# A change to a kernel

A Trainium2 kernel in raw Bass. Each change is traced through the code before it is run; then its result is given, and at the end why.

## The inputs

From the reference program:

~~~python
kernel_name = 'mk_macaron_d1_jaxref_r8_198225'
_drawn_inputs = setup_inputs
def setup_inputs(seed: int=0):
    np.random.seed(seed)
    _w = jnp.asarray
    def _L0_attn_setup():
        import jax, jax.numpy as jnp
        import numpy as np
        EMBED = 128
        HEADS = 16
        HEAD_DIM = EMBED // HEADS
        key = jax.random.key(seed)
        k1, k2, k3, k4, k5 = jax.random.split(key, 5)
        scale = 1.0 / np.sqrt(EMBED)
        return {'x': jax.random.normal(k1, (4, 256, EMBED), dtype=jnp.float32), 'qkv_w': jax.random.uniform(k2, (3 * EMBED, EMBED), minval=-scale, maxval=scale, dtype=jnp.float32), 'qkv_b': jax.random.uniform(k3, (3 * EMBED,), minval=-scale, maxval=scale, dtype=jnp.float32), 'out_w': jax.random.uniform(k4, (EMBED, EMBED), minval=-scale, maxval=scale, dtype=jnp.float32), 'out_b': jax.random.uniform(k5, (EMBED,), minval=-scale, maxval=scale, dtype=jnp.float32)}
    _L0_attn_in = _L0_attn_setup()
    def _L0_ffn_setup():
        import jax, jax.numpy as jnp
        import numpy as np
        DIM = 128
        HIDDEN = 384
        SCALE = 1.0 / 127.0
        def _dequant(w_int, dtype):
            return w_int.astype(dtype) * jnp.asarray(SCALE, dtype)
        key = jax.random.key(seed)
        k_x, k_g, k_u, k_d = jax.random.split(key, 4)
        x = jax.random.normal(k_x, (4, 256, DIM), dtype=jnp.float32)
        w_gate = jax.random.randint(k_g, (HIDDEN, DIM), -127, 128, dtype=jnp.int32)
        w_up = jax.random.randint(k_u, (HIDDEN, DIM), -127, 128, dtype=jnp.int32)
        w_down = jax.random.randint(k_d, (DIM, HIDDEN), -127, 128, dtype=jnp.int32)
        return {'x': x, 'w_gate': w_gate, 'w_up': w_up, 'w_down': w_down}
    _L0_ffn_in = _L0_ffn_setup()
    _d = {'L0_attn_x': _L0_attn_in['x'], 'L0_attn_qkv_w': _L0_attn_in['qkv_w'], 'L0_attn_qkv_b': _L0_attn_in['qkv_b'], 'L0_attn_out_w': _L0_attn_in['out_w'], 'L0_attn_out_b': _L0_attn_in['out_b'], 'L0_ffn_w_gate': _L0_ffn_in['w_gate'], 'L0_ffn_w_up': _L0_ffn_in['w_up'], 'L0_ffn_w_down': _L0_ffn_in['w_down']}
    _x0 = _d['L0_attn_x']
    _d['L0_attn_x'] = jax.random.normal(jax.random.fold_in(jax.random.key(seed), 1), (4, 1024, 128), dtype=_x0.dtype)
    del _x0
    return _d
def setup_inputs(seed=0):
    import zlib
    import numpy as np
    out = dict(_drawn_inputs(seed))
    spreads = {}
    factors = {'L0_attn_qkv_w': 8.0, 'L0_attn_qkv_b': 8.0, 'L0_attn_out_w': 8.0, 'L0_attn_out_b': 64.0}
    for name, (base, spread) in spreads.items():
        noise = np.random.default_rng([zlib.crc32(name.encode()), seed]).standard_normal(out[name].shape)
        drawn = base * np.exp(spread * noise) if base else spread * noise
        out[name] = jnp.asarray(drawn.astype(out[name].dtype))
    for name, factor in factors.items():
        out[name] = (out[name] * factor).astype(out[name].dtype)
    return out
~~~

## The kernel

This version passes the check below. Parts that the changes do not touch are left out, as marked.

~~~python
from contextlib import ExitStack
import concourse.bass as bass
from concourse import mybir
ALU = mybir.AluOpType
ACT = mybir.ActivationFunctionType
AX = mybir.AxisListType
F32 = mybir.dt.float32
BF16 = mybir.dt.bfloat16
I32 = mybir.dt.int32
P = 128
BATCH, SEQ, DIM = 4, 1024, 128
HEADS = 16
DH = DIM // HEADS
HID = 384
SCALE_INT8 = 1.0 / 127.0
SCALE_QK = float(DH) ** -0.5
EPS = 1e-5
ROWS = BATCH * SEQ
TILES = ROWS // P
BLK = 512
BT = BLK // P
NBLK = ROWS // BLK
CH = HID // P
HP = HEADS // 2
PAIRS = BATCH * HP
UQ = 512
KT = SEQ // P
STEPS = KT // 2
PARTS = 3
QK_ROWS = PARTS * PARTS * DH
# ... lines 31 to 45 stand in the diff
    for p in range(head):
        step(p, p % NBUF, p // NBUF)
    with eng.Fori(0, turns) as i:
        for k in range(head, head + NBUF):
# ... lines 50 to 56 stand in the diff
        def psum(name, shape):
# ... lines 58 to 65 stand in the diff
        rstd = sb("rstd", [P, TILES], F32)
        ln_a = sb("ln_a", [P, TILES], F32)
        ln_b = sb("ln_b", [P, TILES], F32)
# ... lines 69 to 75 stand in the diff
        w_up = sb("w_up", [P, HID], F32)
        w_down = sb("w_down", [P, CH, DIM], F32)
# ... lines 78 to 84 stand in the diff
        silu = sb("silu", [P, CH, BLK], F32)
        hid = sb("hid", [P, 2, CH, BLK], F32)
        parts = sb("parts", [P, 2, 2, PARTS, BLK], BF16)
        resid = sb("resid", [P, 2, 2, BLK], F32)
        v_all = sb("v_all", [P, PAIRS, KT, 2 * DH], F32)
        v_stage = sb("v_stage", [P, NBUF, KT, 2, VW], F32)
        q_stack = sb("q_stack", [P, NBUF, 2, SEQ], BF16)
        k_stack = sb("k_stack", [P, NBUF, 2, SEQ], BF16)
# ... lines 93 to 97 left out
        m_rows = sb("m_rows", [2 * PARTS * BT, 2, P], BF16)
# ... lines 99 to 101 left out
        att_stage = sb("att_stage", [P, 2, BT, DIM], F32)
        attT = sb("attT", [P, 2, BLK], F32)
        ps_a = [psum(f"ps_a{h}", [P, 2, 512]) for h in range(2)]
        ps_b = [psum(f"ps_b{h}", [P, 512]) for h in range(2)]
        ps_o = psum("ps_o", [P, 512])
        ps_m = psum("ps_m", [P, 512])
        gate_bank = [ps_a[0][:, 0, :], ps_a[1][:, 0, :], ps_b[0][:, :]]
        up_bank = [ps_a[0][:, 1, :], ps_a[1][:, 1, :], ps_b[1][:, :]]
        q_bank = [ps_a[0][:, 0, :], ps_a[0][:, 1, :]]
        k_bank = [ps_a[1][:, 0, :], ps_a[1][:, 1, :]]
# ... lines 112 to 119 stand in the diff
        stats_done = sem("stats_done")
# ... lines 121 to 127 stand in the diff
        gate_done = sem("gate_done")
        up_done = sem("up_done")
        silu_done = sem("silu_done")
        hid_done = sem("hid_done")
        down_done = sem("down_done")
        res_done = sem("res_done")
# ... lines 134 to 140 stand in the diff
        k_mid_done = sem("k_mid_done")
        q_low_done = sem("q_low_done")
        k_low_done = sem("k_low_done")
        stored = [sem(f"stored{i}") for i in range(2)]
        qk_loaded = [sem(f"qk_loaded{i}") for i in range(NBUF)]
# ... lines 146 to 150 left out
        misc_ready = sem("misc_ready")
        misc_read = sem("misc_read")
        m_rows_ready = sem("m_rows_ready")
        m_loaded = [sem(f"m_loaded{i}") for i in range(2)]
        s_ready = sem("s_ready")
        exp_done = sem("exp_done")
# ... lines 157 to 163 stand in the diff
        attT_copied = sem("attT_copied")
        proj_done = sem("proj_done")
        proj_added = sem("proj_added")
        out_stored = sem("out_stored")
        block = ctx.enter_context(nc.Block())
        @block.sync
# ... lines 170 to 195 stand in the diff
                    dst = q_stack[QK_ROWS:ALL_ROWS, c, h, half * UQ:(half + 1) * UQ]
# ... lines 197 to 204 stand in the diff
                if not (isinstance(p, int) and p == PAIRS - 1):
                    load_max(2 * p + 2, 0, (c + 1) % NBUF)
                if not (isinstance(p, int) and p + NBUF >= PAIRS):
                    sp.wait_ge(s_ready, 4 * STEPS * 2 * (p + 1))
                    load_stacks(p + NBUF, c)
            run_pairs(sp, pair, 1)
            out_t = out.rearrange("(t p) d -> p t d", p=P)
            def write(n, par, b):
                sp.wait_ge(res_done, NBLK + n + 1)
                sp.dma_start(out_t[:, bass.ds(BT * n, BT), :],
                             x[:, bass.ds(BT * n, BT), :]).then_inc(out_stored, 16)
            run_blocks(sp, write)
            sp.wait_ge(out_stored, 16 * NBLK)
        @block.gpsimd
        def _(pool):
            pool.memset(ident[:], 0.0).then_inc(split_chain, 1)
# ... lines 221 to 231 left out
            pool.memset(k_stack[:], 1.0).then_inc(zeroed, 1)
            def split_block(n, par, b):
                pool.wait_ge(resid_done, 2 * n + 2)
                pool.tensor_tensor(parts[:, par, 1, 1, :], resid[:, par, 1, :],
                                   zero[:, :].broadcast_to((P, BLK)), ALU.add).then_inc(k_mid_done, 1)
                pool.wait_ge(k_mid_done, n + 1)
                pool.tensor_tensor(parts[:, par, 1, 2, :], resid[:, par, 1, :], parts[:, par, 1, 1, :],
                                   ALU.subtract).then_inc(k_low_done, 1)
            pool.wait_ge(zeroed, 1)
            run_blocks(pool, split_block)
            def stage_v(p, c):
                if past(p - NBUF + 1):
                    pool.wait_ge(pv_done, 2 * STEPS * (p - NBUF + 1))
                pool.tensor_tensor(v_stage[:, c, :, :, 0:DH],
                                   v_all[:, bass.ds(p, 1), :, :].rearrange("p o k (h d) -> p (o k) h d", h=2),
                                   zero[:, :].unsqueeze(2).unsqueeze(3).broadcast_to((P, KT, 2, DH)),
                                   ALU.add).then_inc(v_staged, 1)
            def split_max(v, half):
                m, hi, mid, low = (nmax[:, half], m_parts[:, half, :, 0, :], m_parts[:, half, :, 1, :],
                                   m_parts[:, half, :, 2, :])
                pool.wait_ge(max_done, 2 * BT * (v + 1))
                if past(v - 1):
                    pool.wait_ge(misc_ready, v - 1)
                z = zero[:, :].unsqueeze(2).broadcast_to((P, 2, BT))
                pool.tensor_tensor(hi, m, z, ALU.add).then_inc(split_chain, 1)
                pool.wait_ge(split_chain, 3 * v + 4)
                pool.tensor_tensor(m_res[:], m, hi, ALU.subtract).then_inc(split_chain, 1)
                pool.wait_ge(split_chain, 3 * v + 5)
# ... lines 260 to 266 stand in the diff
                last = isinstance(p, int) and p == PAIRS - 1
                if not last:
                    stage_v(p + 1, (c + 1) % NBUF)
                split_max(2 * p + 1, 1)
# ... lines 271 to 316 stand in the diff
                for t, bank, done in ((0, q_bank[par], q_done), (1, k_bank[par], k_done)):
                    act.wait_ge(done, n + 1)
                    act.activation(parts[:, par, t, 0, :], bank, ACT.Identity,
# ... lines 320 to 328 stand in the diff
                        act.wait_ge(s_ready, 4 * g + i + 1)
                        if i == 0 and past(g - 1):
                            act.wait_ge(pv_done, g - 1)
                        act.activation(probs[:, s % 2, i, :], ps_b[i % 2][:, :], ACT.Exp,
                                       scale=SCALE_QK).then_inc(exp_done, 1)
                        if s == 0 and i == 2 and past(u):
                            copy_o(u - 1)
            def copy_o(u):
# ... lines 337 to 349 stand in the diff
                    act.wait_ge(attT_done, n - 1)
                act.copy(att_stage[:, par, :, :].rearrange("p t (hp e) -> p t hp e", hp=HP),
# ... lines 352 to 392 stand in the diff
                ins.then_inc(xn_ready, 1)
            def block_stats(n):
                for j in range(BT):
                    t = BT * n + j
                    ins = dve.bn_stats(stats[:, bass.ds(t, 1), :].rearrange("p o s -> p (o s)"),
                                       x[:, bass.ds(t, 1), :].rearrange("p o d -> p (o d)"))
                return ins
            def ffn(f0, l0, with_stats):
                def residual(n):
                    f = f0 + n
                    rows = x[:, bass.ds(BT * n, BT), :].rearrange("p t d -> p (t d)")
                    dve.wait_ge(down_done, f + 1)
                    dve.scalar_tensor_tensor(rows, ps_o[:, :], 0.5, rows, ALU.mult, ALU.add).then_inc(res_done, 1)
                    if with_stats:
                        dve.wait_ge(res_done, f + 1)
# ... lines 408 to 415 stand in the diff
                        dve.tensor_tensor(hid[:, par, c, :], up_bank[c], silu[:, c, :],
# ... lines 417 to 438 stand in the diff
                        dve.wait_ge(k_low_done, n - 1)
# ... lines 440 to 456 stand in the diff
                    dve.wait_ge(m_split, v - 1)
                for h in range(2):
# ... lines 459 to 534 stand in the diff
                    f = f0 + n
                    free = CH * f + c + 1 - CH
                    if c == 0:
                        pe.wait_ge(xT_copied, l0 + n + 1)
                    if past(free):
# ... lines 540 to 546 left out
                def down(n, par):
                    f = f0 + n
                    pe.wait_ge(hid_done, CH * (f + 1))
                    if past(f):
                        pe.wait_ge(res_done, f)
                    for j in range(BT):
                        for c in range(CH):
                            mm = pe.matmul(ps_o[:, j * P:(j + 1) * P], hid[:, par, c, j * P:(j + 1) * P],
                                           w_down[:, c, :], start=(c == 0), stop=(c == CH - 1))
                    mm.then_inc(down_done, 1)
                def step(n, par, b):
                    hidden(n, par, 0)
# ... lines 559 to 573 stand in the diff
                    pe.wait_ge(resid_done, 2 * (n - 1))
                pe.matmul(q_bank[par], w_qkv[:, 0:DIM], xT[:, par, :], start=True, stop=True).then_inc(q_done, 1)
# ... lines 576 to 590 stand in the diff
                index = 2 * BT * v + 2 * s + h
                if kh == 0 and past(index - 1):
                    pe.wait_ge(max_done, index - 1)
                mm = pe.matmul(ps_a[h][:, kh, :], q_stack[0:QK_ROWS, c, h, q0:q0 + P],
                               k_stack[0:QK_ROWS, c, h, kh * 512:(kh + 1) * 512], start=True, stop=True)
                if kh == 1:
                    mm.then_inc(a_ready, 1)
# ... lines 598 to 605 left out
            def pv(u, p, c, s, k):
# ... lines 607 to 618 left out
                if k == 1:
                    mm.then_inc(pv_done, 1)
            def shared_round(r, v, v_half, w):
                if past(r):
                    pe.wait_ge(misc_read, r)
                if w is not None:
                    pe.wait_ge(o_copied, w + 1)
                    for b in range(2):
                        mm = pe.transpose(ps_m[:, b * P:(b + 1) * P], o_sb[:, b * P:(b + 1) * P], ident[:, :])
                if v is not None:
# ... lines 629 to 635 stand in the diff
                    pe.wait_ge(qk_loaded[0], 16 * LOADS)
                for s in range(STEPS):
                    if v == 1 and s == 2:
                        shared_round(0, 0, 0, None)
# ... lines 640 to 642 left out
            def pair(p, c, turn):
                last = isinstance(p, int) and p == PAIRS - 1
                first = isinstance(p, int) and p == 0
                nxt = (c + 1) % NBUF
                for half in range(2):
                    u = 2 * p + half
                    pe.wait_ge(m_loaded[half], 16 * 2 * (p + 1))
                    if half == 0 and not last:
                        pe.wait_ge(qk_loaded[nxt], 16 * LOADS * (turn + (1 if c < NBUF - 1 else 2)))
                    for s in range(STEPS):
                        for i in range(4):
                            if not last:
                                scores_a(u + 2, nxt, half, s, i // 2, i % 2)
                            scores_b(u, c, half, s, i)
                            if i % 2 == 0:
                                if s > 0:
                                    pv(u, p, c, s - 1, i // 2)
                                elif half == 1:
                                    pv(u - 1, p, c, STEPS - 1, i // 2)
                                elif not first:
                                    pv(u - 1, p - 1, (c - 1) % NBUF, STEPS - 1, i // 2)
                        if s == 1:
                            shared_round(u + 1, None if last and half == 1 else u + 1, 1 - half,
                                         None if first and half == 0 else u - 1)
            run_pairs(pe, pair, 4)
# ... lines 668 to 699 stand in the diff
        "wu_t": np.ascontiguousarray(np.asarray(L0_ffn_w_up).T),
        "wd_t": np.ascontiguousarray(np.asarray(L0_ffn_w_down).T),
# ... lines 702 to 709 left out
~~~

## The check

Each version is built for the chip and then run in the instruction-level simulator with its race detector on. The run must end, and the outputs must be finite and agree with the reference within bounds. A version can fail by a data race, a semaphore race, a deadlock, NaN or inf, wrong values, a read of memory that it has not written, or a refusal by the build. The simulator fills memory that was never written with NaN and refuses most reads of bytes that still belong to an earlier tile.

## Change 1, to the kernel above

~~~diff
--- before.py
+++ after.py
@@ -31,15 +31,19 @@
 ALL_ROWS = QK_ROWS + PARTS
 NBUF = 3
 VW = 32
-LOADS = 2 * 2 * PARTS
+LOADS = 1 + PARTS
 def past(count):
     return not isinstance(count, int) or count > 0
-def run_blocks(eng, step):
+def run_blocks(eng, step, after_first=None, before_last=None):
     step(0, 0, 0)
+    if after_first:
+        after_first()
     step(1, 1, 0)
     with eng.Fori(1, NBLK // 2 - 1) as i:
         step(2 * i, 0, i)
         step(2 * i + 1, 1, i)
+    if before_last:
+        before_last()
     step(NBLK - 2, 0, NBLK // 2 - 1)
     step(NBLK - 1, 1, NBLK // 2 - 1)
 def run_pairs(eng, step, head, turns=9):
@@ -50,7 +54,7 @@
             step(i * NBUF + k, k % NBUF, i + k // NBUF)
     for p in range(head + turns * NBUF, PAIRS):
         step(p, p % NBUF, p // NBUF)
-def macaron(nc, x_in, wqkv_t, qkv_b, wo_t, out_b, wg_t, wu_t, wd_t, out):
+def macaron(nc, x_in, wqkv_t, qk_b, v_b, wo_t, out_b, wg_t, wu_t, wd_t, out):
     with ExitStack() as ctx:
         def sb(name, shape, dt):
             return ctx.enter_context(nc.sbuf_tensor(name, shape, dt))
@@ -58,8 +62,8 @@
             return ctx.enter_context(nc.psum_tensor(name, shape, F32))
         def sem(name):
             return ctx.enter_context(nc.semaphore(name))
-        q_scr = nc.dram_tensor("q_parts_scratch", [PAIRS, PARTS, 2, DH, SEQ], BF16).ap()
-        k_scr = nc.dram_tensor("k_parts_scratch", [PAIRS, PARTS, 2, DH, SEQ], BF16).ap()
+        q_scr = nc.dram_tensor("q_parts_scratch", [PAIRS, PARTS, DH, 2, SEQ], BF16).ap()
+        k_scr = nc.dram_tensor("k_parts_scratch", [PAIRS, PARTS, DH, 2, SEQ], BF16).ap()
         x = sb("x", [P, TILES, DIM], F32)
         stats = sb("stats", [P, TILES, 6], F32)
         mean = sb("mean", [P, TILES], F32)
@@ -69,7 +73,7 @@
         ln_d = sb("ln_d", [P, TILES], F32)
         ln_c = sb("ln_c", [P, TILES], F32)
         eps = sb("eps", [P, 1], F32)
-        xn = sb("xn", [P, BT, DIM], F32)
+        xn = sb("xn", [P, 2, BT, DIM], F32)
         xT = sb("xT", [P, 2, BLK], F32)
         wi = sb("wi", [P, 3, HID], I32)
         w_gate = sb("w_gate", [P, HID], F32)
@@ -78,7 +82,7 @@
         w_qkv = sb("w_qkv", [P, 3 * DIM], F32)
         w_out = sb("w_out", [P, DIM], F32)
         b_qk = sb("b_qk", [P, 2], F32)
-        b_v = sb("b_v", [P, DIM], F32)
+        b_v = sb("b_v", [P, 1], F32)
         b_out = sb("b_out", [P, DIM], F32)
         ident = sb("ident", [P, P], F32)
         ident_b = sb("ident_b", [P, P], BF16)
@@ -112,8 +116,9 @@
         v_bank = [ps_b[0][:, :], ps_b[1][:, :]]
         m_psum = ps_m[:, 256:512].bitcast(BF16)[0:2 * PARTS * BT, 0:P]
         o_psum = ps_m[:, 0:256].rearrange("p (b h q c) -> p b h q c", b=2, h=2, q=2)
-        x_loaded = sem("x_loaded")
-        w_loaded = sem("w_loaded")
+        x_loaded = [sem(f"x_loaded{i}") for i in range(2)]
+        ffn_w_loaded = sem("ffn_w_loaded")
+        attn_w_loaded = sem("attn_w_loaded")
         consts_set = sem("consts_set")
         zeroed = sem("zeroed")
         weights_ready = sem("weights_ready")
@@ -121,7 +126,6 @@
         ln_chain = sem("ln_chain")
         var_ready = sem("var_ready")
         std_ready = sem("std_ready")
-        ln_ready = sem("ln_ready")
         xn_ready = sem("xn_ready")
         xT_done = sem("xT_done")
         xT_copied = sem("xT_copied")
@@ -134,7 +138,7 @@
         q_done = sem("q_done")
         k_done = sem("k_done")
         v_done = sem("v_done")
-        v_added = sem("v_added")
+        v_copied = sem("v_copied")
         hi_done = sem("hi_done")
         resid_done = sem("resid_done")
         q_mid_done = sem("q_mid_done")
@@ -157,7 +161,6 @@
         pv_done = sem("pv_done")
         o_copied = sem("o_copied")
         inv_done = sem("inv_done")
-        att_written = sem("att_written")
         bias_added = sem("bias_added")
         staged = sem("staged")
         attT_done = sem("attT_done")
@@ -170,26 +173,38 @@
         def _(sp):
             x_t = x_in.rearrange("(t p) d -> p t d", p=P)
             for b in range(BATCH):
-                sp.dma_start(x[:, KT * b:KT * (b + 1), :], x_t[:, KT * b:KT * (b + 1), :]).then_inc(x_loaded, 16)
+                sp.dma_start(x[:, KT * b:KT * (b + 1), :],
+                             x_t[:, KT * b:KT * (b + 1), :]).then_inc(x_loaded[min(b, 1)], 16)
             def store(n, par, b):
                 for t, scr, ready in ((0, q_scr, q_low_done), (1, k_scr, k_low_done)):
                     sp.wait_ge(ready, n + 1)
                     for i in range(PARTS):
-                        dst = scr[bass.ds(HP * b, HP), i].rearrange("hp h d t -> hp (h d) t")
+                        dst = scr[bass.ds(HP * b, HP), i].rearrange("hp d h t -> hp (d h) t")
                         sp.dma_start(dst[:, :, par * BLK:(par + 1) * BLK],
                                      parts[:, par, t, i, :]).then_inc(stored[par], 16)
-            run_blocks(sp, store)
-            for par in range(2):
-                sp.wait_ge(stored[par], 16 * 2 * PARTS * NBLK // 2)
+            def load_stacks(p, c):
+                k_parts = k_scr[bass.ds(p, 1)].rearrange("o i d h t -> o (i d) (h t)")
+                sp.dma_start(k_stack[0:QK_ROWS, c, :, :],
+                             k_parts.broadcast_to((PARTS, PARTS * DH, 2 * SEQ))).then_inc(qk_loaded[c], 16)
+                for i in range(PARTS):
+                    lo = i * PARTS * DH
+                    q_part = q_scr[bass.ds(p, 1), i].rearrange("o d h t -> o d (h t)")
+                    sp.dma_start(q_stack[lo:lo + PARTS * DH, c, :, :],
+                                 q_part.broadcast_to((PARTS, DH, 2 * SEQ))).then_inc(qk_loaded[c], 16)
+            def wait_stored(blocks):
+                for par in range(2):
+                    sp.wait_ge(stored[par], 16 * 2 * PARTS * blocks // 2)
+            store(0, 0, 0)
+            store(1, 1, 0)
+            wait_stored(2)
             sp.wait_ge(zeroed, 1)
-            def load_stacks(p, c):
-                for h in range(2):
-                    for i in range(PARTS):
-                        lo = i * PARTS * DH
-                        q_part = q_scr[bass.ds(p, 1), i, h].broadcast_to((PARTS, DH, SEQ))
-                        sp.dma_start(q_stack[lo:lo + PARTS * DH, c, h, :], q_part).then_inc(qk_loaded[c], 16)
-                        k_parts = k_scr[bass.ds(p, 1), :, h].rearrange("o i d t -> (o i) d t")
-                        sp.dma_start(k_stack[lo:lo + PARTS * DH, c, h, :], k_parts).then_inc(qk_loaded[c], 16)
+            load_stacks(0, 0)
+            with sp.Fori(1, BATCH) as b:
+                store(2 * b, 0, b)
+                store(2 * b + 1, 1, b)
+            wait_stored(NBLK)
+            for p in range(1, NBUF):
+                load_stacks(p, p)
             def load_max(v, half, c):
                 sp.wait_ge(m_rows_ready, v + 1)
                 for h in range(2):
@@ -197,8 +212,6 @@
                     lo = h * PARTS * BT
                     sp.dma_start(dst.rearrange("i (t q) -> i t q", t=BT),
                                  m_rows[lo:lo + PARTS * BT, half, :]).then_inc(m_loaded[half], 16)
-            for p in range(NBUF):
-                load_stacks(p, p)
             load_max(0, 0, 0)
             def pair(p, c, i):
                 load_max(2 * p + 1, 1, c)
@@ -260,7 +273,7 @@
                 pool.tensor_tensor(mid, m_res[:], z, ALU.add).then_inc(split_chain, 1)
                 pool.wait_ge(split_chain, 3 * v + 6)
                 pool.tensor_tensor(low, m_res[:], mid, ALU.subtract).then_inc(m_split, 1)
-            pool.wait_ge(v_added, NBLK)
+            pool.wait_ge(v_copied, NBLK)
             stage_v(0, 0)
             split_max(0, 0)
             def pair(p, c, i):
@@ -271,46 +284,47 @@
                 if not last:
                     split_max(2 * p + 2, 0)
             pool.wait_ge(xn_ready, 2 * NBLK)
-            pool.wait_ge(w_loaded, 16 * 9)
+            pool.wait_ge(attn_w_loaded, 16 * 5)
             pool.tensor_tensor(x[:], x[:], b_out[:, :].unsqueeze(1).broadcast_to((P, TILES, DIM)),
                                ALU.add).then_inc(bias_added, 1)
             run_pairs(pool, pair, 4)
         @block.scalar
         def _(act):
-            act.dma_start(wi[:, 0, :], wg_t).then_inc(w_loaded, 16)
-            act.dma_start(wi[:, 1, :], wu_t).then_inc(w_loaded, 16)
+            act.dma_start(wi[:, 0, :], wg_t).then_inc(ffn_w_loaded, 16)
+            act.dma_start(wi[:, 1, :], wu_t).then_inc(ffn_w_loaded, 16)
             act.dma_start(wi[:, 2, :].rearrange("p (c d) -> p c d", c=CH),
-                          wd_t.rearrange("(c p) d -> p c d", p=P)).then_inc(w_loaded, 16)
-            act.dma_start(w_qkv[:, :], wqkv_t).then_inc(w_loaded, 16)
-            act.dma_start(w_out[:, :], wo_t).then_inc(w_loaded, 16)
-            for t in range(2):
-                act.dma_start(b_qk[:, t:t + 1],
-                              qkv_b[t * DIM:(t + 1) * DIM].rearrange("(p o) -> p o", o=1)).then_inc(w_loaded, 16)
-            act.dma_start(b_v[:, :], qkv_b[2 * DIM:3 * DIM].rearrange("(o d) -> o d", o=1)
-                          .broadcast_to((P, DIM))).then_inc(w_loaded, 16)
-            act.dma_start(b_out[:, :], out_b.rearrange("(o d) -> o d", o=1)
-                          .broadcast_to((P, DIM))).then_inc(w_loaded, 16)
-            def std(k):
+                          wd_t.rearrange("(c p) d -> p c d", p=P)).then_inc(ffn_w_loaded, 16)
+            def load_attention_weights():
+                act.dma_start(w_qkv[:, :], wqkv_t).then_inc(attn_w_loaded, 16)
+                act.dma_start(w_out[:, :], wo_t).then_inc(attn_w_loaded, 16)
+                act.dma_start(b_qk[:, :], qk_b.rearrange("(t p) -> p t", p=P)).then_inc(attn_w_loaded, 16)
+                act.dma_start(b_v[:, :], v_b.rearrange("(p o) -> p o", o=1)).then_inc(attn_w_loaded, 16)
+                act.dma_start(b_out[:, :], out_b.rearrange("(o d) -> o d", o=1)
+                              .broadcast_to((P, DIM))).then_inc(attn_w_loaded, 16)
+            def std(k, lo, hi):
                 act.wait_ge(var_ready, k + 1)
-                act.activation(rstd[:, :], ln_a[:, :], ACT.Sqrt, bias=eps[:, 0:1]).then_inc(std_ready, 1)
+                act.activation(rstd[:, lo:hi], ln_a[:, lo:hi], ACT.Sqrt, bias=eps[:, 0:1]).then_inc(std_ready, 1)
             def copy_xT(L, par):
                 act.wait_ge(xT_done, L + 1)
                 act.copy(xT[:, par, :], ps_m[:, :]).then_inc(xT_copied, 1)
-            def ffn(f0, l0):
+            def ffn(f0, l0, after_first=None):
                 def step(n, par, b):
                     f = f0 + n
                     for c in range(CH):
+                        if c == CH - 1 and not (isinstance(n, int) and n == NBLK - 1):
+                            copy_xT(l0 + n + 1, 1 - par)
                         act.wait_ge(gate_done, CH * f + c + 1)
                         if past(CH * f + c + 1 - CH):
                             act.wait_ge(hid_done, CH * f + c + 1 - CH)
                         act.activation(silu[:, c, :], gate_bank[c], ACT.Silu).then_inc(silu_done, 1)
-                    if not (isinstance(n, int) and n == NBLK - 1):
-                        copy_xT(l0 + n + 1, 1 - par)
-                copy_xT(l0, 0)
-                run_blocks(act, step)
-            std(0)
-            ffn(0, 0)
-            std(1)
+                run_blocks(act, step, after_first)
+            std(0, 0, KT)
+            copy_xT(0, 0)
+            load_attention_weights()
+            ffn(0, 0, lambda: std(1, KT, TILES))
+            std(2, 0, TILES - BT)
+            copy_xT(NBLK, 0)
+            std(3, TILES - BT, TILES)
             def qkv_step(n, par, b):
                 if past(b):
                     act.wait_ge(stored[par], 16 * 2 * PARTS * b)
@@ -320,9 +334,12 @@
                                    bias=b_qk[:, t:t + 1]).then_inc(hi_done, 1)
                 if not (isinstance(n, int) and n == NBLK - 1):
                     copy_xT(NBLK + n + 1, 1 - par)
-            copy_xT(NBLK, 0)
+                v_dst = v_all[:, bass.ds(HP * b, HP), par * BT:(par + 1) * BT, :].rearrange("p hp t e -> p t hp e")
+                act.wait_ge(v_done, n + 1)
+                act.copy(v_dst, v_bank[par].rearrange("p (t hp e) -> p t hp e", t=BT, hp=HP)).then_inc(v_copied, 1)
+            act.wait_ge(attn_w_loaded, 16 * 5)
             run_blocks(act, qkv_step)
-            def unit(u, p, c, half):
+            def unit(u, half):
                 for s in range(STEPS):
                     g = STEPS * u + s
                     for i in range(4):
@@ -337,13 +354,11 @@
                 act.wait_ge(pv_done, STEPS * (u + 1))
                 act.wait_ge(misc_ready, u + 1)
                 act.copy(o_sb[:, :], ps_o[:, 0:256]).then_inc(o_copied, 1)
-            def first_pair(p, c, i):
-                unit(2 * p, p, c, 0)
-                unit(2 * p + 1, p, c, 1)
-            unit(0, 0, 0, 0)
-            unit(1, 0, 0, 1)
+            for half in range(2):
+                unit(half, half)
             with act.Fori(1, PAIRS) as p:
-                first_pair(p, 0, 0)
+                for half in range(2):
+                    unit(2 * p + half, half)
             copy_o(2 * PAIRS - 1)
             def proj_step(n, par, b):
                 if past(n - 1):
@@ -352,41 +367,42 @@
                          att[:, bass.ds(HP * b, HP), par * BT:(par + 1) * BT, :]
                          .rearrange("p hp t e -> p t hp e")).then_inc(staged, 1)
                 act.wait_ge(attT_done, n + 1)
-                act.copy(attT[:, par, :], ps_m[:, :]).then_inc(attT_copied, 1)
-            act.wait_ge(att_written, 2 * PAIRS)
-            run_blocks(act, proj_step)
-            std(2)
+                if past(n - 1):
+                    act.wait_ge(proj_done, n - 1)
+                act.activation(attT[:, par, :], ps_b[par][:, :], ACT.Identity,
+                               bias=b_v[:, 0:1]).then_inc(attT_copied, 1)
+            act.wait_ge(misc_read, 2 * PAIRS + 2)
+            run_blocks(act, proj_step, before_last=lambda: std(4, 0, TILES - 2 * BT))
+            copy_xT(2 * NBLK, 0)
+            std(5, TILES - 2 * BT, TILES)
             ffn(NBLK, 2 * NBLK)
         @block.vector
         def _(dve):
             dve.memset(eps[:, :], EPS).then_inc(consts_set, 1)
-            dve.wait_ge(w_loaded, 16 * 9)
-            dve.tensor_scalar(w_gate[:, :], wi[:, 0, :], SCALE_INT8, None, ALU.mult)
-            dve.tensor_scalar(w_up[:, :], wi[:, 1, :], SCALE_INT8, None, ALU.mult)
-            dve.tensor_scalar(w_down[:, :, :].rearrange("p c d -> p (c d)"), wi[:, 2, :], SCALE_INT8, None,
-                              ALU.mult).then_inc(weights_ready, 1)
             chain = [0]
             def link(ins):
                 chain[0] += 1
                 ins.then_inc(ln_chain, 1)
                 dve.wait_ge(ln_chain, chain[0])
-            def finish_stats(k):
-                mean_e, ss_e, mean_o, ss_o = stats[:, :, 1], stats[:, :, 2], stats[:, :, 4], stats[:, :, 5]
-                link(dve.tensor_tensor(ln_a[:, :], mean_e, mean_o, ALU.subtract))
-                link(dve.scalar_tensor_tensor(ln_b[:, :], ln_a[:, :], 0.25, ln_a[:, :], ALU.mult, ALU.mult))
-                link(dve.tensor_tensor(ln_c[:, :], ss_e, ss_o, ALU.add))
-                dve.scalar_tensor_tensor(ln_a[:, :], ln_c[:, :], 1.0 / DIM, ln_b[:, :], ALU.mult,
+            def variance(lo, hi):
+                t = slice(lo, hi)
+                mean_e, ss_e, mean_o, ss_o = stats[:, t, 1], stats[:, t, 2], stats[:, t, 4], stats[:, t, 5]
+                dve.tensor_tensor(ln_c[:, t], ss_e, ss_o, ALU.add)
+                dve.tensor_tensor(ln_d[:, t], mean_e, mean_o, ALU.add)
+                link(dve.tensor_tensor(ln_a[:, t], mean_e, mean_o, ALU.subtract))
+                dve.tensor_scalar(mean[:, t], ln_d[:, t], 0.5, None, ALU.mult)
+                link(dve.scalar_tensor_tensor(ln_b[:, t], ln_a[:, t], 0.25, ln_a[:, t], ALU.mult, ALU.mult))
+                dve.scalar_tensor_tensor(ln_a[:, t], ln_c[:, t], 1.0 / DIM, ln_b[:, t], ALU.mult,
                                          ALU.add).then_inc(var_ready, 1)
-                link(dve.tensor_tensor(ln_d[:, :], mean_e, mean_o, ALU.add))
-                link(dve.tensor_scalar(mean[:, :], ln_d[:, :], 0.5, None, ALU.mult))
+            def inverse(k, lo, hi):
                 dve.wait_ge(std_ready, k + 1)
-                link(dve.reciprocal(rstd[:, :], rstd[:, :]))
-            def norm(n, L):
-                if past(L):
-                    dve.wait_ge(xT_done, L)
+                link(dve.reciprocal(rstd[:, lo:hi], rstd[:, lo:hi]))
+            def norm(n, L, par):
+                if past(L - 1):
+                    dve.wait_ge(xT_done, L - 1)
                 for j in range(BT):
                     t = BT * n + j
-                    ins = dve.tensor_scalar(xn[:, j, :],
+                    ins = dve.tensor_scalar(xn[:, par, j, :],
                                             x[:, bass.ds(t, 1), :].rearrange("p o d -> p (o d)"),
                                             mean[:, bass.ds(t, 1)], rstd[:, bass.ds(t, 1)],
                                             ALU.subtract, ALU.mult)
@@ -408,8 +424,8 @@
                         block_stats(n).then_inc(stats_done, 1)
                 def step(n, par, b):
                     f = f0 + n
-                    if not (isinstance(n, int) and n == NBLK - 1):
-                        norm(n + 1, l0 + n + 1)
+                    if not (isinstance(n, int) and n >= NBLK - 2):
+                        norm(n + 2, l0 + n + 2, par)
                     for c in range(CH):
                         dve.wait_ge(silu_done, CH * f + c + 1)
                         dve.wait_ge(up_done, CH * f + c + 1)
@@ -417,22 +433,37 @@
                                           ALU.mult).then_inc(hid_done, 1)
                         if c == 0 and past(n):
                             residual(n - 1)
-                norm(0, l0)
-                run_blocks(dve, step)
-                residual(NBLK - 1)
-            for b in range(BATCH):
-                dve.wait_ge(x_loaded, 16 * BATCH)
-                for j in range(2):
-                    ins = block_stats(2 * b + j)
-            ins.then_inc(stats_done, 1)
-            dve.wait_ge(stats_done, 1)
-            finish_stats(0)
-            ffn(0, 0, True)
-            dve.wait_ge(stats_done, 1 + NBLK)
-            finish_stats(1)
+                return step, residual
+            def x_stats(first, blocks):
+                for n in blocks:
+                    ins = block_stats(n)
+                link(ins)
+            dve.wait_ge(x_loaded[0], 16)
+            x_stats(0, range(2))
+            variance(0, KT)
+            dve.wait_ge(ffn_w_loaded, 16 * 3)
+            dve.tensor_scalar(w_gate[:, :], wi[:, 0, :], SCALE_INT8, None, ALU.mult)
+            dve.tensor_scalar(w_up[:, :], wi[:, 1, :], SCALE_INT8, None, ALU.mult)
+            dve.tensor_scalar(w_down[:, :, :].rearrange("p c d -> p (c d)"), wi[:, 2, :], SCALE_INT8, None,
+                              ALU.mult).then_inc(weights_ready, 1)
+            inverse(0, 0, KT)
+            norm(0, 0, 0)
+            norm(1, 1, 1)
+            dve.wait_ge(x_loaded[1], 16 * (BATCH - 1))
+            x_stats(1, range(2, NBLK))
+            variance(KT, TILES)
+            step, residual = ffn(0, 0, True)
+            run_blocks(dve, step, after_first=lambda: inverse(1, KT, TILES))
+            dve.wait_ge(stats_done, NBLK - 1)
+            variance(0, TILES - BT)
+            inverse(2, 0, TILES - BT)
+            norm(0, NBLK, 0)
+            residual(NBLK - 1)
+            dve.wait_ge(stats_done, NBLK)
+            variance(TILES - BT, TILES)
+            inverse(3, TILES - BT, TILES)
+            norm(1, NBLK + 1, 1)
             def qkv_step(n, par, b):
-                if not (isinstance(n, int) and n == NBLK - 1):
-                    norm(n + 1, NBLK + n + 1)
                 for t, bank in ((0, q_bank[par]), (1, k_bank[par])):
                     dve.wait_ge(hi_done, 2 * n + t + 1)
                     if t == 1 and past(n - 1):
@@ -440,17 +471,14 @@
                     dve.scalar_tensor_tensor(resid[:, par, t, :], bank, b_qk[:, t:t + 1],
                                              parts[:, par, t, 0, :], ALU.add,
                                              ALU.subtract).then_inc(resid_done, 1)
-                dve.wait_ge(v_done, n + 1)
-                v_dst = v_all[:, bass.ds(HP * b, HP), par * BT:(par + 1) * BT, :].rearrange("p hp t e -> p t hp e")
-                dve.tensor_tensor(v_dst, v_bank[par].rearrange("p (t hp e) -> p t hp e", t=BT, hp=HP),
-                                  b_v[:, :].rearrange("p (hp e) -> p hp e", hp=HP).unsqueeze(1)
-                                  .broadcast_to((P, BT, HP, 2 * DH)), ALU.add).then_inc(v_added, 1)
                 dve.wait_ge(resid_done, 2 * n + 1)
                 dve.tensor_copy(parts[:, par, 0, 1, :], resid[:, par, 0, :]).then_inc(q_mid_done, 1)
                 dve.wait_ge(q_mid_done, n + 1)
                 dve.tensor_tensor(parts[:, par, 0, 2, :], resid[:, par, 0, :], parts[:, par, 0, 1, :],
                                   ALU.subtract).then_inc(q_low_done, 1)
-            norm(0, NBLK)
+                if not (isinstance(n, int) and n >= NBLK - 2):
+                    norm(n + 2, NBLK + n + 2, par)
+            dve.wait_ge(attn_w_loaded, 16 * 5)
             run_blocks(dve, qkv_step)
             def maxima(v, half, s):
                 if s == 0 and past(v - 1):
@@ -459,76 +487,85 @@
                     dve.wait_ge(a_ready, 2 * BT * v + 2 * s + h + 1)
                     dve.tensor_reduce(nmax[:, half, h, s:s + 1], ps_a[h][:, :, :], AX.XY, ALU.max,
                                       negate=True).then_inc(max_done, 1)
-            def shared_round(r, v, v_half, w, w_pair, w_half):
+            def read_max(r, v, v_pair, v_half):
                 dve.wait_ge(misc_ready, r + 1)
-                if v is not None:
-                    if past(v - 1):
-                        dve.wait_ge(m_loaded[v_half], 16 * 2 * v_pair(v, v_half))
-                    ins = dve.tensor_copy(m_rows[:, v_half, :], m_psum)
-                    ins.then_inc(m_rows_ready, 1)
-                if w is None:
-                    dve.wait_ge(m_rows_ready, v + 1)
-                    dve.sem_inc(misc_read, 1)
-                    return
+                if past(v_pair):
+                    dve.wait_ge(m_loaded[v_half], 16 * 2 * v_pair)
+                dve.tensor_copy(m_rows[:, v_half, :], m_psum).then_inc(m_rows_ready, 1)
+            def read_sums(r):
+                dve.wait_ge(misc_ready, r + 1)
                 dve.reciprocal(o_inv[:, :, :].rearrange("p b (h q) -> p b h q", h=2),
                                o_psum[:, :, :, :, DH]).then_inc(inv_done, 1)
+            def write_rows(w, w_pair, w_half):
                 dve.wait_ge(inv_done, w + 1)
                 for h in range(2):
                     dst = att[:, bass.ds(w_pair, 1), w_half * BT:(w_half + 1) * BT, h * DH:(h + 1) * DH]
                     ins = dve.tensor_tensor(
                         dst.rearrange("p o (q b) e -> p b (o q) e", b=2), o_psum[:, :, h, :, 0:DH],
                         o_inv[:, :, 2 * h:2 * h + 2].unsqueeze(3).broadcast_to((P, 2, 2, DH)), ALU.mult)
-                    if h == 1:
-                        ins.then_inc(misc_read, 1)
-            def v_pair(v, v_half):
-                return v // 2 if isinstance(v, int) else v_pairs[0]
-            v_pairs = [None]
+                ins.then_inc(misc_read, 1)
             for s in range(STEPS):
                 maxima(0, 0, s)
             maxima(1, 1, 0)
             maxima(1, 1, 1)
-            shared_round(0, 0, 0, None, None, None)
+            read_max(0, 0, 0, 0)
+            dve.wait_ge(m_rows_ready, 1)
+            dve.sem_inc(misc_read, 1)
             maxima(1, 1, 2)
             maxima(1, 1, 3)
-            def pair(p, c, i):
+            def pair(p):
                 last = isinstance(p, int) and p == PAIRS - 1
                 first = isinstance(p, int) and p == 0
                 for half in range(2):
                     u = 2 * p + half
+                    before = not (first and half == 0)
                     for s in range(STEPS):
                         if not last:
                             maxima(u + 2, half, s)
                         if s == 1:
-                            v_pairs[0] = p if half == 0 else p + 1
-                            v = None if last and half == 1 else u + 1
-                            w = None if first and half == 0 else u - 1
-                            shared_round(u + 1, v, 1 - half, w, p if half == 1 else p - 1, 1 - half)
-            pair(0, 0, 0)
+                            if not (last and half == 1):
+                                read_max(u + 1, u + 1, p + half, 1 - half)
+                            if before:
+                                read_sums(u + 1)
+                            else:
+                                dve.wait_ge(m_rows_ready, u + 2)
+                                dve.sem_inc(misc_read, 1)
+                        if s == 2 and before:
+                            write_rows(u - 1, p + half - 1, 1 - half)
+            pair(0)
             with dve.Fori(1, PAIRS - 1) as p:
-                pair(p, 0, 0)
-            pair(PAIRS - 1, 0, 0)
-            shared_round(2 * PAIRS + 1, None, None, 2 * PAIRS - 1, PAIRS - 1, 1)
-            dve.wait_ge(misc_read, 2 * PAIRS + 2)
-            dve.sem_inc(att_written, 2 * PAIRS)
+                pair(p)
+            pair(PAIRS - 1)
+            read_sums(2 * PAIRS + 1)
+            write_rows(2 * PAIRS - 1, PAIRS - 1, 1)
             def proj_step(n, par, b):
                 rows = x[:, bass.ds(BT * n, BT), :].rearrange("p t d -> p (t d)")
                 dve.wait_ge(proj_done, n + 1)
-                dve.tensor_tensor(rows, ps_o[:, :], rows, ALU.add).then_inc(proj_added, 1)
+                dve.tensor_tensor(rows, ps_a[par][:, 0, :], rows, ALU.add).then_inc(proj_added, 1)
                 dve.wait_ge(proj_added, n + 1)
                 block_stats(n).then_inc(stats_done, 1)
+            def first_variance():
+                dve.wait_ge(stats_done, 2 * NBLK - 2)
+                variance(0, TILES - 2 * BT)
             dve.wait_ge(bias_added, 1)
-            run_blocks(dve, proj_step)
-            dve.wait_ge(stats_done, 1 + 2 * NBLK)
-            finish_stats(2)
-            ffn(NBLK, 2 * NBLK, False)
+            run_blocks(dve, proj_step, before_last=first_variance)
+            inverse(4, 0, TILES - 2 * BT)
+            norm(0, 2 * NBLK, 0)
+            norm(1, 2 * NBLK + 1, 1)
+            dve.wait_ge(stats_done, 2 * NBLK)
+            variance(TILES - 2 * BT, TILES)
+            inverse(5, TILES - 2 * BT, TILES)
+            step, residual = ffn(NBLK, 2 * NBLK, False)
+            run_blocks(dve, step)
+            residual(NBLK - 1)
         @block.tensor
         def _(pe):
-            def transpose_xn(L):
+            def transpose_xn(L, par):
                 pe.wait_ge(xn_ready, L + 1)
                 if past(L):
                     pe.wait_ge(xT_copied, L)
                 for j in range(BT):
-                    mm = pe.transpose(ps_m[:, j * P:(j + 1) * P], xn[:, j, :], ident[:, :])
+                    mm = pe.transpose(ps_m[:, j * P:(j + 1) * P], xn[:, par, j, :], ident[:, :])
                 mm.then_inc(xT_done, 1)
             def ffn(f0, l0):
                 def hidden(n, par, c):
@@ -559,15 +596,16 @@
                     if past(n):
                         down(n - 1, 1 - par)
                     hidden(n, par, 1)
+                    if not (isinstance(n, int) and n == NBLK - 1):
+                        transpose_xn(l0 + n + 1, 1 - par)
                     hidden(n, par, 2)
-                    if not (isinstance(n, int) and n == NBLK - 1):
-                        transpose_xn(l0 + n + 1)
-                transpose_xn(l0)
                 run_blocks(pe, step)
                 down(NBLK - 1, 1)
             pe.wait_ge(consts_set, 2)
+            transpose_xn(0, 0)
             pe.wait_ge(weights_ready, 1)
             ffn(0, 0)
+            transpose_xn(NBLK, 0)
             def qkv_step(n, par, b):
                 pe.wait_ge(xT_copied, NBLK + n + 1)
                 if past(n - 1):
@@ -576,15 +614,14 @@
                 pe.matmul(k_bank[par], w_qkv[:, DIM:2 * DIM], xT[:, par, :],
                           start=True, stop=True).then_inc(k_done, 1)
                 if not (isinstance(n, int) and n == NBLK - 1):
-                    transpose_xn(NBLK + n + 1)
+                    transpose_xn(NBLK + n + 1, 1 - par)
                 if past(n - 1):
-                    pe.wait_ge(v_added, n - 1)
+                    pe.wait_ge(v_copied, n - 1)
                 for j in range(BT):
                     mm = pe.matmul(v_bank[par][:, j * P:(j + 1) * P], xT[:, par, j * P:(j + 1) * P],
                                    w_qkv[:, 2 * DIM:3 * DIM], start=True, stop=True)
                 mm.then_inc(v_done, 1)
-            transpose_xn(NBLK)
-            pe.wait_ge(res_done, NBLK)
+            pe.wait_ge(attn_w_loaded, 16 * 5)
             run_blocks(pe, qkv_step)
             def scores_a(v, c, half, s, h, kh):
                 q0 = half * UQ + s * P
@@ -629,7 +666,7 @@
                     pe.wait_ge(m_split, v + 1)
                     mm = pe.transpose(m_psum, m_parts[:, v_half].rearrange("p h i t -> p (h i t)"), ident_b[:, :])
                 mm.then_inc(misc_ready, 1)
-            pe.wait_ge(v_added, NBLK)
+            pe.wait_ge(v_copied, NBLK)
             pe.wait_ge(resid_done, 2 * NBLK)
             for v in range(2):
                 if v == 0:
@@ -668,32 +705,42 @@
             for k in range(2):
                 pv(2 * PAIRS - 1, PAIRS - 1, (PAIRS - 1) % NBUF, STEPS - 1, k)
             shared_round(2 * PAIRS + 1, None, None, 2 * PAIRS - 1)
-            pe.wait_ge(misc_read, 2 * PAIRS + 2)
+            def transpose_att(n, par):
+                pe.wait_ge(staged, n + 1)
+                if past(n - 1):
+                    pe.wait_ge(attT_copied, n - 1)
+                for j in range(BT):
+                    mm = pe.transpose(ps_b[par][:, j * P:(j + 1) * P], att_stage[:, par, j, :], ident[:, :])
+                mm.then_inc(attT_done, 1)
             def proj_step(n, par, b):
-                pe.wait_ge(staged, n + 1)
-                if past(n):
-                    pe.wait_ge(attT_copied, n)
+                if not (isinstance(n, int) and n == NBLK - 1):
+                    transpose_att(n + 1, 1 - par)
+                pe.wait_ge(attT_copied, n + 1)
+                if past(n - 1):
+                    pe.wait_ge(proj_added, n - 1)
                 for j in range(BT):
-                    mm = pe.transpose(ps_m[:, j * P:(j + 1) * P], att_stage[:, par, j, :], ident[:, :])
-                mm.then_inc(attT_done, 1)
-                pe.wait_ge(attT_copied, n + 1)
-                if past(n):
-                    pe.wait_ge(proj_added, n)
-                for j in range(BT):
-                    mm = pe.matmul(ps_o[:, j * P:(j + 1) * P], attT[:, par, j * P:(j + 1) * P], w_out[:, :],
+                    mm = pe.matmul(ps_a[par][:, 0, j * P:(j + 1) * P], attT[:, par, j * P:(j + 1) * P], w_out[:, :],
                                    start=True, stop=True)
                 mm.then_inc(proj_done, 1)
+            pe.wait_ge(misc_read, 2 * PAIRS + 2)
+            transpose_att(0, 0)
             run_blocks(pe, proj_step)
+            transpose_xn(2 * NBLK, 0)
+            pe.wait_ge(proj_added, NBLK)
             ffn(NBLK, 2 * NBLK)
 def kernel(L0_attn_x, L0_attn_qkv_w, L0_attn_qkv_b, L0_attn_out_w, L0_attn_out_b, L0_ffn_w_gate, L0_ffn_w_up,
            L0_ffn_w_down):
     import numpy as np
     import concourse.bacc as bacc
     from concourse.bass_utils import run_bass_kernel_spmd as run
+    w_qk = np.asarray(L0_attn_qkv_w)[:2 * DIM].reshape(2, HP, 2, DH, DIM).transpose(0, 1, 3, 2, 4)
+    w_all = np.concatenate([w_qk.reshape(2 * DIM, DIM), np.asarray(L0_attn_qkv_w)[2 * DIM:]])
+    b_qk = np.asarray(L0_attn_qkv_b)[:2 * DIM].reshape(2, HP, 2, DH).transpose(0, 1, 3, 2)
     arrays = {
         "x_in": np.ascontiguousarray(L0_attn_x).reshape(ROWS, DIM),
-        "wqkv_t": np.ascontiguousarray(np.asarray(L0_attn_qkv_w).T),
-        "qkv_b": np.ascontiguousarray(L0_attn_qkv_b),
+        "wqkv_t": np.ascontiguousarray(w_all.T),
+        "qk_b": np.ascontiguousarray(b_qk).reshape(2 * DIM),
+        "v_b": np.ascontiguousarray(np.asarray(L0_attn_qkv_b)[2 * DIM:]),
         "wo_t": np.ascontiguousarray(np.asarray(L0_attn_out_w).T),
         "out_b": np.ascontiguousarray(L0_attn_out_b),
         "wg_t": np.ascontiguousarray(np.asarray(L0_ffn_w_gate).T),
~~~

### Trace

1. Hunks in diff order.
- `LOADS = 1 + PARTS` (4); `run_blocks` gains `after_first`, called after `step(0, 0, 0)`, and `before_last`.
- The signature takes `qk_b` and `v_b`. Scratch becomes `[PAIRS, PARTS, DH, 2, SEQ]`; `xn` gets two slots; `b_v` becomes `[P, 1]`.
- `x_loaded` becomes two semaphores and `w_loaded` splits into `ffn_w_loaded` and `attn_w_loaded`. `ln_ready` and `att_written` go; `v_added` becomes `v_copied`.
- sync: batch 0 is stored, then `load_stacks(0, 0)`; k is loaded in one broadcast DMA.
- gpsimd: the waits are renamed.
- scalar: `std(k, lo, hi)` works on tile ranges; the xT copy precedes the last silu; v evacuation moves to ACT; `attT` gets a bias from `ps_b[par]`.
- vector: `variance` and `inverse` work on ranges; `norm` runs two blocks ahead; the shared round splits into `read_max`, `read_sums` and `write_rows`; stats and projection are restructured.
- tensor: `transpose_xn` moves between hidden 1 and 2; projection uses `ps_b[par]` and `ps_a[par][:, 0]`.
- host: q/k weights and bias are permuted to (pair, d, h).

2. Scratch and stacks. `store(0)` and `store(1)` put 6 DMAs each on `stored[0]` and `stored[1]`, 96 each. `wait_stored(2)` waits 16*2*3*2//2 = 96 on both, the full count. Pair 0 reads `t` 0..1023 of batch 0, exactly those two blocks. k rows: `broadcast_to((PARTS, 24, 2048))` gives row r*24 + j*8 + d = part j; q rows i*24 + r*8 + d = part i. All nine part products occur. Four DMAs per pair match `LOADS` = 4. `sp.wait_ge(zeroed, 1)` stands before the first load. The host permutation makes parts rows (hp, d, h), which fits `"hp d h t -> hp (d h) t"`. Closed.

3. First statistics. `x_loaded[0]` reaches 16 with batch 0, `x_loaded[1]` reaches 48, and the waits are 16 and 16*3. `x_stats(0, range(2))` fills `stats` tiles 0..7, and `link` waits for the last bn_stats. `variance(0, 8)`: ln_c and ln_d are written, ln_a is linked, mean is written, ln_b is linked, and then ln_a is rewritten. The linked ln_b comes after the mean write, so the mean has completed on this FIFO engine before use. `var_ready` is 1; ACT `std(0, 0, KT)` writes `rstd[:, 0:8]`; `inverse(0, 0, KT)` waits `std_ready` 1. `norm(0)` and `norm(1)` read tiles 0..7, all covered. Closed.

4. Who writes `rstd[:, 8:32]`, and before which read? The DVE order is: `variance(KT, TILES)` (`var_ready` = 2), then `run_blocks(dve, step, after_first=lambda: inverse(1, KT, TILES))`. `run_blocks` runs `step(0, 0, 0)` first and `after_first()` second. DVE `step(0, 0, 0)` begins with `if not (isinstance(n, int) and n >= NBLK - 2): norm(n + 2, l0 + n + 2, par)`. With n = 0 and NBLK = 8 this is `norm(2, 2, 0)`.
 Inside it, t = BT*2 + j = 8, 9, 10, 11, and the operands are `mean[:, 8]` and `rstd[:, 8]` onward. The mean was written by `variance(8, 32)`. In the first layer norm `rstd[:, 8:12]` is written only by `std(1, KT, TILES)` on ACT and by `inverse(1, KT, TILES)` on DVE, which comes later in DVE order.

5. Does any wait in `norm(2, 2, 0)` order it after `std(1)`? The only one is `dve.wait_ge(xT_done, L - 1)`, value 1, met by the PE's `transpose_xn(0, 0)`. ACT issues `std(1, ...)` from its own `after_first`, after its step 0 silus and `copy_xT(1, 1)`. `transpose_xn(0, 0)` needs only `xn_ready` 1 and `consts_set`, nothing from `std(1)`. DVE first waits `std_ready` 2 inside `inverse(1)`, after `norm(2)`. The read is therefore not ordered after the write.

6. Is the write at least ordered after the read? `std(1)` waits `var_ready` 2, whose increment precedes `norm(2)` on DVE. ACT step 0 waits `gate_done` 1..3 and `xT_done` 2; those need `xn_ready` 2 (norms 0 and 1), `weights_ready` and `xT_copied`. None needs `xn_ready` 3. The `hid_done` wait is guarded by `past(c + 1 - 3)`, false for c = 0..2. So ACT can write `rstd[:, 8:32]` while DVE reads `rstd[:, 8:12]`: unordered both ways, on the same bytes. Three results are possible: never-written bytes (NaN), the square root without its reciprocal, or a mixture. None is right, because `inverse(1)` always follows `norm(2)`.

7. Relative timing. When DVE posts `var_ready` 2 it goes straight into `norm(2)`, since `xT_done` 1 was posted long before. ACT is either already waiting at `std(1)`, released by that same increment, or still in its step 0. In the first case the sqrt write and the scalar read run together; in the second the read meets unwritten bytes and the unordered write follows.

8. Steady state of the FFN. PE step n: hidden 0, down(n-1), hidden 1, transpose(n+1), hidden 2. At n = 3, transpose(4) needs `xn_ready` 5, given by norm(4) in DVE step 2, which needed `xT_done` 3, given in PE step 1. No cycle. ACT `copy_xT(n+1)` overwrites the slot of block n-1 after `gate_done` of block n, and PE matmuls complete in program order. Closed.

9. Second layer norm. Residuals 0..6 run in `run_blocks`, so `stats_done` reaches 7 = `NBLK - 1`; `residual(7)` gives 8. `variance(0, 28)` covers blocks 0..6 and tiles 28..31 come afterwards. `norm(2, 10, 0)` in the qkv phase runs after `inverse(2)` and `inverse(3)`, so the fault of step 4 does not recur there. In layer three `variance(0, 24)` comes after `stats_done` 14, and `inverse(5)` stands before `run_blocks`. That closes too.

10. Attention tail. `read_sums` reads and `write_rows` raises `misc_read` one s later; the PE's next round waits `misc_read` r, so `ps_m` stays held. The v bias becomes a per-partition bias of the transposed attention, partition = feature, valid since normalised weights sum to 1. ACT waits `misc_read` 2*16 + 2 = 34: rounds 0 and 1 give one each by `sem_inc`, and 32 `write_rows` give the rest. Closed.

11. Weighing. The only fault found is `norm(2)` in DVE step 0 against `std(1)` and `inverse(1)`. It is early and independent of data. The missing order between DVE's read of `rstd[:, 8:12]` and ACT's write exists on every schedule; never-written bytes are met only where the read comes first. The forecast is a race report on `rstd`, with a read of the unwritten bytes as the nearest alternative.

Verdict before the run: it fails with a data race (chance of passing: 4 in 100).

### Result

The version was refused by the build.

~~~text
ValueError: Your last dimension for qk_b ap.ap=[[1, 128], [128, 2]] isn't contiguous! This results in O(n) DMAs for 1 element each. Fix or silence with `dma_start(..., allow_slow_non_contiguous=True)` or `with nc.allow_non_contiguous_dma(reason=...)`, which add [1, 1] padding
  line 754, in kernel: macaron(nc, *args, out)
  line 291, in macaron: @block.scalar
  line 323, in _: load_attention_weights()
  line 300, in load_attention_weights: act.dma_start(b_qk[:, :], qk_b.rearrange("(t p) -> p t", p=P)).then_inc(attn_w_loaded, 16)
~~~

## Trying a fix

The message names `qk_b` with `[[1, 128], [128, 2]]`: 128 partitions at step 1, then two elements 128 apart, so the last dimension of `"(t p) -> p t"` is not contiguous. The change merged two bias loads into this one. Interleaving the two columns on the host gives `[[2, 128], [1, 2]]` and keeps one DMA, so the five-load count stands; two DMAs would alter four waits. Two faults behind it are mended too. Steps 4 to 6 give `norm(2)` before `inverse(1)`, cured by moving the inverse ahead of `run_blocks`. The projection has a cycle: `std(4)` waits `var_ready` 5, hence `stats_done` 14 and `proj_done` 6; PE step 5 first waits `staged` 7, given by ACT step 6, which follows `std(4)`. That call must follow ACT's last projection step.

~~~diff
--- before.py
+++ after.py
@@ -298,5 +298,5 @@
                 act.dma_start(w_qkv[:, :], wqkv_t).then_inc(attn_w_loaded, 16)
                 act.dma_start(w_out[:, :], wo_t).then_inc(attn_w_loaded, 16)
-                act.dma_start(b_qk[:, :], qk_b.rearrange("(t p) -> p t", p=P)).then_inc(attn_w_loaded, 16)
+                act.dma_start(b_qk[:, :], qk_b.rearrange("(p t) -> p t", p=P)).then_inc(attn_w_loaded, 16)
                 act.dma_start(b_v[:, :], v_b.rearrange("(p o) -> p o", o=1)).then_inc(attn_w_loaded, 16)
                 act.dma_start(b_out[:, :], out_b.rearrange("(o d) -> o d", o=1)
@@ -373,5 +373,6 @@
                                bias=b_v[:, 0:1]).then_inc(attT_copied, 1)
             act.wait_ge(misc_read, 2 * PAIRS + 2)
-            run_blocks(act, proj_step, before_last=lambda: std(4, 0, TILES - 2 * BT))
+            run_blocks(act, proj_step)
+            std(4, 0, TILES - 2 * BT)
             copy_xT(2 * NBLK, 0)
             std(5, TILES - 2 * BT, TILES)
@@ -454,5 +455,6 @@
             variance(KT, TILES)
             step, residual = ffn(0, 0, True)
-            run_blocks(dve, step, after_first=lambda: inverse(1, KT, TILES))
+            inverse(1, KT, TILES)
+            run_blocks(dve, step)
             dve.wait_ge(stats_done, NBLK - 1)
             variance(0, TILES - BT)
@@ -740,5 +742,5 @@
         "x_in": np.ascontiguousarray(L0_attn_x).reshape(ROWS, DIM),
         "wqkv_t": np.ascontiguousarray(w_all.T),
-        "qk_b": np.ascontiguousarray(b_qk).reshape(2 * DIM),
+        "qk_b": np.ascontiguousarray(b_qk.reshape(2, DIM).T).reshape(2 * DIM),
         "v_b": np.ascontiguousarray(np.asarray(L0_attn_qkv_b)[2 * DIM:]),
         "wo_t": np.ascontiguousarray(np.asarray(L0_attn_out_w).T),
~~~

The bias source becomes contiguous pairs with the same values in each column. DVE now waits `std_ready` 2 before its step 0; ACT's step 0 needs `xn_ready` 2, `weights_ready`, `xT_copied` 1 and PE work whose `silu_done` and `hid_done` guards are off, so no cycle is seen. ACT finishes all eight projections before `std(4)`, and DVE asks for it only in `inverse(4)`. Counts are unchanged. The left-out lines and a build that never reached the vector block remain the risk. Chance of passing: 77 in 100.

The patched version passed the check.

The run confirms the contiguous bias load and a clean whole; it was not run on a chip. The patch cures the refusal, while neither ordering edit was tested alone. "That call must follow ACT's last projection step" is false: after ACT step 6 suffices. The change's overlap of `std(4)` with the last two steps is given up, and DVE's step 0 products now wait for `std(1)`. The claim about reuse guards partly guesses at left-out lines.

## Why change 1 failed

The deciding rule is the builder's, stated in its message: in a raw Bass kernel like this one, a DMA's last dimension must be contiguous, unless the call or its context allows the slow form with `allow_slow_non_contiguous=True` or `nc.allow_non_contiguous_dma(reason=...)`. The Trainium skill's DMA page gives the reason: a strided last dimension lowers to one descriptor per element, here 256. Before the change each column was loaded alone with `"(p o) -> p o", o=1`, so its last dimension of more than one element stepped by 1; `v_b` still does that.

The recount adds two ordering rules, though no run shows either fault. A read of `rstd` needs a wait between it and the write by another engine. A wait must not stand, in its own engine's order, ahead of an increment on which the awaited event depends: `std(4)` before ACT step 6 broke this, for DVE's variance needs PE step 5, which needs what ACT stages in step 6.

On a chip. The build refuses this version, so no program exists and nothing reaches a chip.

The trace in hindsight. No step visited the cause. Step 1 lists `qk_b` in the signature, and of the permuted host arrays step 2 checks only which feature lands in which row. The rewritten bias load was never given its strides.

Step 9 closes layer three on the count `stats_done` 14 without asking which ACT step PE step 5 needs, so the projection cycle was missed, and step 11 calls the `rstd` fault the only one found.

Step 10 also miscounts. `PAIRS` is `BATCH * HP` = 4 * 8 = 32, not 16. The wait `2 * PAIRS + 2` is 66: two `sem_inc` rounds plus 64 calls of `write_rows`. The conclusion that the counts match survives.

Steps 4 to 6 found a separate ordering fault that the printed lines support, but no run shows it, since the build stopped first. In the patched version `inverse(1, KT, TILES)` stands before `run_blocks(dve, step)` and waits for `std_ready` 2, ahead of `norm(2, 2, 0)`.

To carry over. When a change merges several small DMA loads into one through a rearrange, write out the [step, count] pairs of the DRAM side and check that the last dimension of more than one element steps by 1, or that the slow form is allowed on purpose.
